# A change to a kernel

A Trainium2 kernel in raw Bass for eight cores. Each change is traced through the code before it is run; then its result is given, and at the end why.

## The inputs

From the reference program:

~~~python
kernel_name = 'mk_seq_postln_d1_jaxref_r8_28b925'
_drawn_inputs = setup_inputs
def setup_inputs(seed: int=0):
    np.random.seed(seed)
    _w = jnp.asarray
    def _L0_attn_setup():
        import math
        import jax, jax.numpy as jnp
        import numpy as np
        B, T, C, H = (8, 128, 128, 16)
        HD = C // H
        key = jax.random.key(seed)
        ks = jax.random.split(key, 7)
        return {'x': jax.random.normal(ks[0], (B, T, C), dtype=jnp.float32), 'Wattn': jax.random.normal(ks[1], (C, 3 * C), dtype=jnp.float32) * 0.02, 'battn': jax.random.normal(ks[2], (3 * C,), dtype=jnp.float32) * 0.02, 'Wproj': jax.random.normal(ks[3], (C, C), dtype=jnp.float32) * 0.02, 'bproj': jax.random.normal(ks[4], (C,), dtype=jnp.float32) * 0.02, 'embk': jax.random.normal(ks[5], (T, HD), dtype=jnp.float32) * 0.02, 'embv': jax.random.normal(ks[6], (T, HD), dtype=jnp.float32) * 0.02}
    _L0_attn_in = _L0_attn_setup()
    def _L0_ffn_setup():
        import jax, jax.numpy as jnp
        import numpy as np
        B, S, H, I, E_ROUTED, TOP_K = (8, 256, 128, 256, 8, 2)
        def _expert(x, Wg, Wu, Wd):
            return jax.nn.silu(x @ Wg.T) * (x @ Wu.T) @ Wd.T
        key = jax.random.key(seed)
        ks = jax.random.split(key, 9)
        s = 0.02
        return {'x': jax.random.normal(ks[0], (B, S, H), dtype=jnp.float32), 'Wg_s': jax.random.normal(ks[1], (I, H), dtype=jnp.float32) * s, 'Wu_s': jax.random.normal(ks[2], (I, H), dtype=jnp.float32) * s, 'Wd_s': jax.random.normal(ks[3], (H, I), dtype=jnp.float32) * s, 'Wg': jax.random.normal(ks[4], (E_ROUTED, I, H), dtype=jnp.float32) * s, 'Wu': jax.random.normal(ks[5], (E_ROUTED, I, H), dtype=jnp.float32) * s, 'Wd': jax.random.normal(ks[6], (E_ROUTED, H, I), dtype=jnp.float32) * s, 'Wr': jax.random.normal(ks[7], (E_ROUTED, H), dtype=jnp.float32) * s, 'rb': jnp.zeros((E_ROUTED,), dtype=jnp.float32)}
    _L0_ffn_in = _L0_ffn_setup()
    _d = {'L0_attn_x': _L0_attn_in['x'], 'L0_attn_Wattn': _L0_attn_in['Wattn'], 'L0_attn_battn': _L0_attn_in['battn'], 'L0_attn_Wproj': _L0_attn_in['Wproj'], 'L0_attn_bproj': _L0_attn_in['bproj'], 'L0_attn_embk': _L0_attn_in['embk'], 'L0_attn_embv': _L0_attn_in['embv'], 'L0_ffn_Wg_s': _L0_ffn_in['Wg_s'], 'L0_ffn_Wu_s': _L0_ffn_in['Wu_s'], 'L0_ffn_Wd_s': _L0_ffn_in['Wd_s'], 'L0_ffn_Wg': _L0_ffn_in['Wg'], 'L0_ffn_Wu': _L0_ffn_in['Wu'], 'L0_ffn_Wd': _L0_ffn_in['Wd'], 'L0_ffn_Wr': _L0_ffn_in['Wr'], 'L0_ffn_rb': _L0_ffn_in['rb']}
    _x0 = _d['L0_attn_x']
    _d['L0_attn_x'] = jax.random.normal(jax.random.fold_in(jax.random.key(seed), 1), (16, 256, 128), dtype=_x0.dtype)
    del _x0
    return _d
def setup_inputs(seed=0):
    import zlib
    import numpy as np
    out = dict(_drawn_inputs(seed))
    spreads = {'L0_ffn_rb': (0.0, 0.8)}
    factors = {'L0_attn_Wattn': 7.242,
     'L0_attn_battn': 8.0,
     'L0_attn_Wproj': 6.179,
     'L0_attn_bproj': 2.747,
     'L0_attn_embk': 8.0,
     'L0_attn_embv': 8.0,
     'L0_ffn_Wg_s': 6.703,
     'L0_ffn_Wu_s': 6.509,
     'L0_ffn_Wd_s': 6.449,
     'L0_ffn_Wg': 8.0,
     'L0_ffn_Wu': 8.0,
     'L0_ffn_Wd': 8.0,
     'L0_ffn_Wr': 8.0}
    for name, (base, spread) in spreads.items():
        noise = np.random.default_rng([zlib.crc32(name.encode()), seed]).standard_normal(out[name].shape)
        drawn = base * np.exp(spread * noise) if base else spread * noise
        out[name] = jnp.asarray(drawn.astype(out[name].dtype))
    for name, factor in factors.items():
        out[name] = (out[name] * factor).astype(out[name].dtype)
    return out
~~~

## The kernel

This version passes the check below. Parts that the changes do not touch are left out, as marked.

~~~python
from contextlib import ExitStack
import concourse.bass as bass
from concourse import mybir
ALU = mybir.AluOpType
ACT = mybir.ActivationFunctionType
AX = mybir.AxisListType
F32 = mybir.dt.float32
F16 = mybir.dt.float16
BF16 = mybir.dt.bfloat16
I32 = mybir.dt.int32
CORES = 8
P = 128
EPS = 1e-5
H = 16
# ... lines 15 to 22 left out
        self.half, self.root, self.prod, self.square = (work[:, i, :] for i in range(4))
# ... lines 24 to 28 left out
def layer_norm_step(nc, dve, chain, base, src, src_ready, w, step):
# ... lines 30 to 48 left out
    elif step == 6:
        nc.vector.scalar_tensor_tensor(out=w.square, in0=w.square, scalar=-5.0 / 3.0, in1=w.square, op0=ALU.add,
                                       op1=ALU.mult).then_inc(chain, 1)
    elif step == 7:
        for to in (w.root, w.prod):
            nc.vector.scalar_tensor_tensor(out=to, in0=w.square, scalar=1.25, in1=to, op0=ALU.add,
                                           op1=ALU.mult).then_inc(chain, 1)
    elif step == 8:
        nc.vector.tensor_tensor(w.square, w.prod, w.root, ALU.mult).then_inc(chain, 1)
        nc.vector.tensor_scalar(w.half, w.root, -1.5 ** 3, None, ALU.mult).then_inc(chain, 1)
    elif step == 9:
        nc.vector.scalar_tensor_tensor(out=w.root, in0=w.square, scalar=-2.0 / 3.0, in1=w.half, op0=ALU.add,
                                       op1=ALU.mult).then_inc(chain, 1)
def layer_norm_apply(nc, dve, root_ready, value, dst, src, w, done):
    dve.wait_ge(root_ready, value)
    for i in range(w.rows):
        nc.vector.tensor_scalar(dst[:, i, :], src[:, i, :], w.mean_var[:, i, 0:1], w.root[:, i:i + 1], ALU.subtract,
                                ALU.mult).then_inc(done, 1)
def attention_and_experts(nc, x, first, Wkv, xT1, bv, Wp, bp, ekrows, evrows, Wup, Wdn, WrT, rb,
                          ident_in, masks_in, quad_mask_in, seld_in, causal_in, tri_in, out):
    B, T, C = x.shape
    D = C // H
    REL = T - P
    G = T // 8
    PAIRS = G // 2
    SCALE = 1.0 / float(D) ** 0.5
    QUADS = H // 4
    E1, I = Wup.shape[2], Wup.shape[3]
    E = E1 - 1
    TILES = B * T // P
    CH = T // P
# ... lines 80 to 86 stand in the diff
    assert B == 2 and C == P and T == 2 * P and D == 8 and I == 2 * P
    ctx = ExitStack()
    with ctx:
        def sem(name):
            return ctx.enter_context(nc.semaphore(name))
        def sb(name, shape, dt):
            return ctx.enter_context(nc.sbuf_tensor(name, shape, dt))
        xTh = sb("xTh", [P, TILES * P], F16)
        xTl = sb("xTl", [P, TILES * P], F16)
        wuph = sb("wuph", [P, 2, E1, I], F16)
        wupl = sb("wupl", [P, 2, E1, I], F16)
        wdnh = sb("wdnh", [P, E1, 2, C], F16)
        wdnl = sb("wdnl", [P, E1, 2, C], F16)
# ... lines 100 to 102 left out
        tri = sb("tri", [P, E, E], F32)
        ident = sb("ident", [P, P], F32)
        wp = sb("wp", [P, C], F32)
        yT1 = [sb(f"yT1_{n}", [P, T], F32) for n in range(B)]
        sums = [sb(f"sums{n}", [P, G], F32) for n in range(B)]
        sums_turned = [sb(f"sums_turned{n}", [G, P], F32) for n in range(B)]
        rden = [sb(f"rden{n}", [P, T], F32) for n in range(B)]
        yT2 = [sb(f"yT2_{n}", [P, T], F32) for n in range(B)]
        xpb = [sb(f"xpb{n}", [P, 2, C], F32) for n in range(B)]
        ln = [LayerNorm(sb, f"ln{n}", CH) for n in range(B)]
        ln2 = [LayerNorm(sb, f"ln2_{c}", CH) for c in range(B)]
        eps_col = sb("eps_col", [P, 1], F32)
        std = sb("std", [P, CH], F32)
        root_warm = sb("root_warm", [P, 1], F32)
        silu_warm = sb("silu_warm", [P, 1], F32)
# ... lines 118 to 125 stand in the diff
        wr32 = sb("wr32", [P, E], F32)
        first_in = sb("first_in", [P, T + C + 2], F32)
        wkv = sb("wkv", [P, 2 * C], F32)
# ... lines 129 to 142 left out
        evw = sb("evw", [P, 2, 16, 8, D], F32)
# ... lines 144 to 147 left out
        quads = sb("quads", [P, QUADS * (G * 32 + 2 * T)], F16)
        q_quad = quads[:, 0:QUADS * G * 32].rearrange("p (q g c) -> p q g c", q=QUADS, g=G)
        q_spread, k_spread = (quads[:, at:at + QUADS * T].rearrange("p (q t) -> p q t", q=QUADS)
                              for at in (QUADS * G * 32, QUADS * (G * 32 + T)))
        q2rep = [sb("q2rep0", [P, H, T // 2], F16), sb("q2rep1", [P, H, T], F16)]
        q2 = [sb(f"q2_{m}", [P, G, P], F16) for m in range(B)]
        ks = [sb(f"ks{m}", [P, 2, T], F16) for m in range(B)]
        v1 = [sb(f"v1_{m}", [P, 2, H, 32], F32) for m in range(B)]
        nmax = sb("nmax", [P, G], F32)
# ... lines 157 to 166 stand in the diff
        by_unit = qbd[:, :, :, :].rearrange("p a g c -> p (a g c)").bitcast(F32)
        acc = [by_unit[:, TOK * c:TOK * (c + 1)].rearrange("p (i c) -> p i c", i=CH) for c in range(0, 2)]
        res = [by_unit[:, TOK * c:TOK * (c + 1)].rearrange("p (i c) -> p i c", i=CH) for c in range(2, 4)]
        sg = [by_unit[:, TOK * i:TOK * (i + 1)] for i in range(4, 4 + HELD)]
        hid = [by_unit[:, TOK * i:TOK * (i + 1)] for i in range(4 + HELD, 4 + 2 * HELD)]
        hidh, hidl = ([quads[:, TOK * i:TOK * (i + 1)] for i in range(at, at + KEPT)] for at in (0, KEPT))
        SEL = TB + [XB]
        GU, DB = TB + S[0:2], S[2:4]
        rows = XB[:, 0:2 * C].rearrange("p (i c) -> p i c", i=2)
        LG = XB[:, T:T + TILES * E]
        qd = [nc.dram_tensor(f"qd{m}", [2, D, H, (T // 2, T)[m]], F16, kind="Internal").ap() for m in range(B)]
# ... lines 178 to 192 stand in the diff
        bv_in = sem("bv_in")
        bp_in = sem("bp_in")
        masks_ready = sem("masks_ready")
        quad_mask_ready = sem("quad_mask_ready")
        seld_ready = sem("seld_ready")
        causal_ready = sem("causal_ready")
        ident_ready = sem("ident_ready")
        ek_in = sem("ek_in")
# ... lines 201 to 208 stand in the diff
        v_rest_ready = sem("v_rest_ready")
        nmax_ready = sem("nmax_ready")
# ... lines 211 to 216 stand in the diff
        k_ready = sem("k_ready")
        qhi_done = sem("qhi_done")
        qlo_done = sem("qlo_done")
# ... lines 220 to 239 left out
        tr_out_a = sem("tr_out_by_scalar")
        tr_out_v = sem("tr_out_by_vector")
        y_ready = sem("y_ready")
# ... lines 243 to 249 stand in the diff
        y1_back = [sem("y1_back0"), sem("y1_back1")]
        y2_back = [sem("y2_back0"), sem("y2_back1")]
        ln_chain = sem("ln_chain")
# ... lines 253 to 255 left out
        ysum_done = sem("ysum_done")
        yT_done = sem("yT_done")
        xpb_done = sem("xpb_done")
        proj_ready = sem("proj_ready")
        xturn_ready = sem("xturn_ready")
        xh_done = sem("xh_done")
# ... lines 262 to 267 stand in the diff
        up_ready = sem("up_ready")
        silu_done = sem("silu_done")
# ... lines 270 to 285 left out
        GROUPS = [(28, 1), (28, 0), (24, 1), (24, 0), (20, 1), (20, 0), (0, 0), (16, 1), (16, 0), (4, 0), (12, 0),
                  (8, 0)]
        SLOT = [[4, 5, 6, 7, 8, 9, 10, 11, 12, 13, None, None], [3, 4, 5, 6, 8, 9, 10, 11, 12, 13, None, None]]
        NG = len(GROUPS)
        PT1_LAST = 7
        BY_DVE = [[2, 4, 7, 9], [1, 3, 4, 5, 7, 9, 10]]
        BY_ACT = [[i for i in range(NG) if i not in by_dve] for by_dve in BY_DVE]
# ... lines 293 to 300 left out
        def y_bank(i, n):
            if i < 2:
                return bank(i, n)
            return bank(2 + i % 2, n) if n else TB[i % 2]
# ... lines 305 to 311 left out
        def group_out_wait(eng, n, g):
            done, by = (tr_out_a, BY_ACT) if g in BY_ACT[n] else (tr_out_v, BY_DVE)
            eng.wait_ge(done, sum(map(len, by[:n])) + count(g, by[n]))
# ... lines 315 to 334 left out
        def _(sp):
# ... lines 336 to 340 left out
            def spread_q(m):
                sp.wait_ge(q_spill[m], 32)
                src = qd[m].rearrange("a d h t -> (a d) (h t)")
                sp.dma_start(q2rep[m][:, :, :].rearrange("p h t -> p (h t)"),
                             src.unsqueeze(1).broadcast_to([2 * D, 8, src.shape[1]])).then_inc(q2rep_in[m], 16)
            def spill_quads(i, part_done, src, spilled):
                sp.wait_ge(*part_done)
                sp.dma_start(qk_by_channel[i].rearrange("a c t -> c a t"), src[:, :, :]).then_inc(spilled, 16)
# ... lines 349 to 357 left out
            def back_y1(n):
                sp.wait_ge(y1_spill[n], 16)
                sp.dma_start(yT1[n][:, :], by_channel(n)).then_inc(y1_back[n], 16)
# ... lines 361 to 364 left out
            def spread_rden(n):
                sp.wait_ge(rden_spill[n], 16)
                sp.dma_start(rden[n][:, :], rdend[n].unsqueeze(0).broadcast_to([D, H, T])).then_inc(y1_back[n], 16)
            def spill_y2(n):
                y_out_wait(sp, n, 2)
                y_out_wait(sp, n, 3)
                for quad in range(4):
                    at = slice(32 * quad, 32 * quad + 32)
# ... lines 373 to 382 stand in the diff
            sp.dma_start(masks[:, :, :].rearrange("p a s -> p (a s)"), masks_in).then_inc(masks_ready, 16)
            sp.dma_start(wkv[:, :], Wkv).then_inc(wkv_in, 16)
# ... lines 385 to 399 left out
            sp.dma_start(evw[:, :, :, :, :].rearrange("p b j r d -> p (b j r d)"), evrows).then_inc(ev_in, 16)
# ... lines 401 to 406 left out
            sp.dma_start(tri[:, :, :].rearrange("p a b -> p (a b)"), tri_in).then_inc(router_in, 16)
# ... lines 408 to 420 left out
            for c in range(B):
                sp.wait_ge(fin_done, (c + 1) * CH)
                sp.dma_start(o[:, c * CH:c * CH + CH, :], res[c][:, :, :]).then_inc(stored, 16)
            sp.wait_ge(stored, 16 * B)
        @block.gpsimd
        def _(pool):
            for base, width in ((0, P), (PB[G // 2], 2 * P)):
                by_group = prob[:, base:base + G // 2 * width].rearrange("p (g w) -> p g w", w=width)
                for part in range(2):
                    g = part * G // 4
                    nc.gpsimd.memset(by_group[:, g:g + G // 4, width - P + 8 * g + 16:width], 0.0).then_inc(prob_zeroed, 1)
            def residual(n):
# ... lines 433 to 478 stand in the diff
                                        ALU.subtract).then_inc(lo_done, 1)
            for n in range(B * UNITS):
                low(n)
        @block.tensor
        def _(pe):
            def keep_warm(times):
                for _ in range(times):
# ... lines 486 to 492 left out
            def project_v(m, bank_):
                for i in range(2):
                    last = nc.tensor.matmul(bank_[:, C * i:C * i + C], xTb[m][:, P * i:P * i + P], wv, start=True,
                                            stop=True)
                last.then_inc(v_ready, 1)
            def select(s):
# ... lines 499 to 502 left out
                for a in range(2):
                    pe.wait_ge((qbdh_v, qbdl_v)[a], min(s, 2) + 1)
                    last = nc.tensor.matmul(SEL[s][64 * a:64 * a + 64, :], seld[:, :],
# ... lines 506 to 522 left out
            def scores(n, o):
# ... lines 524 to 546 left out
                else:
                    for a in range(2):
                        for quad in range(QUADS):
                            at = slice(32 * quad, 32 * quad + 32)
                            nc.tensor.matmul(bank(o, n)[at, 256 * a:256 * a + W2], q_quad[:, quad, 2 * j + a, :],
                                             k_spread[:, quad, 0:W2], start=(a == 0), stop=False,
                                             skip_group_check=True, tile_position=(0, 32 * quad))
# ... lines 554 to 556 left out
                for a in range(2):
# ... lines 558 to 561 left out
                    nc.tensor.matmul(out_[:, s0:W2], qr, ekh[:, off + s0:off + W2], start=False, stop=False,
                                     skip_group_check=True)
                    nc.tensor.matmul(out_[:, s0:W2], qr, ekl[:, off + s0:off + W2], start=False, stop=False,
                                     skip_group_check=True)
                nc.tensor.matmul(bank(o, n)[:, :].rearrange("p (a w) -> p a w", a=2)[:, :, W2 - 16:W2],
                                 causal_sel[:, 0:P], causal_sel[:, P:P + 32].rearrange("p (a s) -> p a s", a=2),
                                 start=False, stop=True, skip_group_check=True).then_inc(score_ready, 1)
            def turn(n, i):
                g0, blk = GROUPS[i]
                done = 1 + max(ORDER.index(g0 // 2), ORDER.index(g0 // 2 + 1))
                pe.wait_ge(exp_done, n * PAIRS + done)
                if i >= 3:
                    group_out_wait(pe, n, i - 3)
# ... lines 575 to 578 left out
                for j in range(4):
                    at = PB[g0 + j] + P * blk
                    last = nc.tensor.transpose(TB[i % 3][:, P * j:P * j + P], prob[:, at:at + P], ident[:, :])
                last.then_inc(tr_ready, 1)
            def content(n, i, blk):
                if blk == 1:
                    group_out_wait(pe, n, PT1_LAST)
                    pe.wait_ge(exp_done, n * PAIRS + 13 + i)
                else:
                    group_out_wait(pe, n, BY_ACT[n][-1])
                    group_out_wait(pe, n, BY_DVE[n][-1])
                src = (pt1 if blk else pt0)[:, :].rearrange("p (g h t) -> p g h t", h=H, t=8)
                for jj in range(2):
                    for hq in range(4):
                        h = 4 * (2 * i + jj) + hq
                        o = bank(i, n)[32 * hq:32 * hq + 32, T * jj + P * blk:T * jj + T]
                        last = nc.tensor.matmul(o, v1[n][:, blk, h, :], src[:, :, h, :],
                                                start=(jj == 0 and blk == 1), stop=(blk == 0),
# ... lines 597 to 622 stand in the diff
            def project_out(n):
                if n == 0:
                    pe.wait_ge(v_done, 2)
# ... lines 626 to 629 left out
                pe.wait_ge(yT_done, n + 1)
                for i in range(2):
                    last = nc.tensor.matmul(XB[:, C * i:C * i + C], yT1[n][:, P * i:P * i + P], wp[:, :], start=(i == 0),
                                            stop=True, skip_group_check=True)
                last.then_inc(proj_ready, 1)
            def turn_rows(n):
                pe.wait_ge(x1_done, 2 * n + 2)
                for i in range(2):
                    last = nc.tensor.transpose(XB[:, P * i:P * i + P], acc[n][:, i, :], ident[:, :])
                last.then_inc(xturn_ready, 1)
# ... lines 640 to 680 left out
            turn(0, NG - 1)
# ... lines 682 to 684 left out
            content(0, 0, 0)
            content(0, 1, 0)
            turn_sums(0)
# ... lines 688 to 695 stand in the diff
                        turn(1, i)
            content(1, 0, 1)
            turn(1, NG - 2)
# ... lines 699 to 712 stand in the diff
                if u == 0:
                    pe.wait_ge(xl_done, c + 1)
                if n >= HELD:
                    pe.wait_ge(hid_done, n - HELD + 1)
                elif n == 2:
                    pe.wait_ge(sums_out, 2)
                elif n >= len(TB):
# ... lines 720 to 728 left out
            def down(n):
# ... lines 730 to 732 left out
                elif n >= 2:
                    pe.wait_ge(acc_done, (n - 1 if n < B * E1 - 1 else n - 3) * CH)
# ... lines 735 to 738 left out
                for half in range(2):
                    pe.wait_ge(hi_done, 2 * n + half + 1)
                    pe.wait_ge(lo_done, 2 * n + half + 1)
                    for i in range(CH):
                        hh, hl = (t[(2 * n + half) % KEPT][:, P * i:P * i + P] for t in (hidh, hidl))
                        o = down_bank(n)[:, P * i:P * i + P]
                        nc.tensor.matmul(o, hh, wdnh[:, e, half, :], start=(half == 0 and i == 0), stop=False,
                                         skip_group_check=True)
                        nc.tensor.matmul(o, hh, wdnl[:, e, half, :], start=False, stop=False, skip_group_check=True)
                        end = nc.tensor.matmul(o, hl, wdnh[:, e, half, :], start=False, stop=(half == 1),
                                               skip_group_check=True)
# ... lines 750 to 767 left out
        def _(act):
            def bias_q(m):
# ... lines 770 to 772 left out
                nc.scalar.activation(qs[m][:, 0, :], XB[:, 0:T], ACT.Identity, bias=bqk_col[:, 0:1]).then_inc(qhi_done, 1)
            def bias_k(m, kb):
                act.wait_ge(k_ready, m + 1)
                nc.scalar.activation(ks[m][:, 0, :], kb, ACT.Identity, bias=bks_col[:, 0:1]).then_inc(khi_done, 1)
            def exps(n, o):
                j = ORDER[o]
                act.wait_ge(max_done, n * PAIRS + o + 1)
                if n and o in (0, 12):
                    act.wait_ge(tr_ready, n * NG - (2 if o == 0 else 0))
                W2 = 16 * (j + 1)
                for a in range(2):
                    g = 2 * j + a
                    last = nc.scalar.activation(prob[:, PB[g]:PB[g] + W2], bank(o, n)[:, 256 * a:256 * a + W2],
                                                ACT.Exp, bias=nmax[:, g:g + 1], accum_out=sums[n][:, g:g + 1])
                last.then_inc(exp_done, 1)
            def turned(n, i):
                g0, blk = GROUPS[i]
                act.wait_ge(tr_ready, n * NG + i + 1)
                dst = pt1[:, P * (g0 - G // 2):P * (g0 - G // 2) + 512] if blk else pt0[:, P * g0:P * g0 + 512]
                nc.scalar.activation(dst, TB[i % 3][:, :], ACT.Copy).then_inc(tr_out_a, 1)
            def take_y(n, i):
                y_ready_wait(act, n, i)
                if i == 0:
                    if n:
                        act.wait_ge(y1_spill[n - 1], 16)
                    nc.scalar.activation(z1[:, 0:2, :], bank(0, n)[:, :], ACT.Copy).then_inc(y_out_a, 1)
                else:
# ... lines 800 to 808 stand in the diff
                nc.scalar.activation(sums_turned[n][:, :], TB[2][0:G, 0:P], ACT.Copy).then_inc(sums_out, 1)
            def rows_hi(n):
                act.wait_ge(xturn_ready, n + 1)
                nc.scalar.activation(xTh[:, n * T:n * T + T], XB[:, 0:T], ACT.Copy).then_inc(xh_done, 1)
# ... lines 813 to 819 stand in the diff
            bias_q(0)
            act.wait_ge(bks_ready, 1)
# ... lines 822 to 825 left out
            for n in range(B):
# ... lines 827 to 870 left out
        def _(dve):
# ... lines 872 to 893 left out
            def quads(first_quad):
                dve.wait_ge(q_spread_in, 4 * 16)
                dve.wait_ge(quad_mask_ready, 16)
                for quad in range(first_quad, first_quad + 2):
                    nc.vector.tensor_tensor(*by_quad_head(quad), ALU.mult).then_inc(quad_v, 1)
            def q_by_token(m, p):
                dve.wait_ge(q2rep_in[m], 16)
                nc.vector.tensor_tensor(*by_token(m, p), ALU.mult).then_inc(q2_done, 1)
            def take_selected(s):
                g = G - 4 * (s + 1)
                dve.wait_ge(sel_ready, s + 1)
                nc.vector.tensor_tensor(q2[0][:, g:g + 4, :], SEL[s][:, :].rearrange("p (g c) -> p g c", g=4),
                                        masks[:, 1, :].unsqueeze(1).broadcast_to([P, 4, P]), ALU.mult).then_inc(sel_done, 1)
            def maxima(n, o):
# ... lines 908 to 910 left out
                nc.vector.tensor_reduce(nmax[:, 2 * j:2 * j + 2],
                                        bank(o, n)[:, :].rearrange("p (a w) -> p a w", a=2)[:, :, 0:W2],
                                        AX.X, ALU.max, negate=True).then_inc(max_done, 1)
            def turned(n, i):
                g0, blk = GROUPS[i]
                dve.wait_ge(tr_ready, n * NG + i + 1)
                dst = pt1[:, P * (g0 - G // 2):P * (g0 - G // 2) + 512] if blk else pt0[:, P * g0:P * g0 + 512]
                nc.vector.tensor_copy(dst, TB[i % 3][:, :]).then_inc(tr_out_v, 1)
            def take_y(n, i):
                y_ready_wait(dve, n, i)
                if i == 1:
                    if n:
                        dve.wait_ge(y1_spill[n - 1], 16)
                    nc.vector.tensor_copy(z1[:, 2:4, :], bank(1, n)[:, :].rearrange("p (j t) -> p j t", j=2)).then_inc(y_out_v, 1)
                else:
# ... lines 926 to 943 stand in the diff
                    dve.wait_ge(xpb_done, n + 1)
                    nc.vector.tensor_tensor(xpb[n][:, :, :], rows, xpb[n][:, :, :], ALU.add).then_inc(residual_done, 1)
                elif step <= LayerNorm.STEPS:
                    layer_norm_step(nc, dve, ln_chain, n * ln[0].count(), xpb[n], lambda i: (residual_done, n + 1), ln[n],
                                    step - 1)
# ... lines 949 to 954 left out
            def add_bias(c):
                dve.wait_ge(logit_ready, c + 1)
                nc.vector.tensor_tensor(logit[:, c * CH:c * CH + CH, :],
                                        LG[:, E * CH * c:E * CH * (c + 1)].rearrange("p (t e) -> p t e", e=E),
                                        rb_bc[:, :].unsqueeze(1).broadcast_to([P, CH, E]), ALU.add).then_inc(logit_done, 1)
            nc.vector.memset(warm[:, :], 0.0).then_inc(warm_ready, 1)
            for c in range(B):
                nc.vector.memset(weight[c][:, :, 0:1], 1.0).then_inc(ones_done, 1)
            nc.vector.memset(eps_col[:, :], EPS).then_inc(eps_ready, 1)
            nc.vector.memset(nmax[:, :], 0.0).then_inc(nmax_ready, 1)
            for m in range(B):
                nc.vector.memset(v1[m][:, :, :, D:32], 0.0).then_inc(v_rest_ready, 1)
            nc.vector.memset(ekl[64:P, :], 0.0).then_inc(ek_ready, 1)
            dve.wait_ge(xT_in[0], 16)
            nc.vector.tensor_scalar(bks_col[:, :], bqk_col[:, 1:2], SCALE, None, ALU.mult).then_inc(bks_ready, 1)
            dve.wait_ge(wkv_in, 16)
            nc.vector.tensor_scalar(wk, wk, SCALE, None, ALU.mult).then_inc(wk_scaled, 1)
# ... lines 972 to 1030 left out
            def hidden(n):
# ... lines 1032 to 1034 left out
                nc.vector.tensor_tensor(hid[n % HELD][:, :], sg[n % HELD][:, :], GU[n % HELD][:, TOK:2 * TOK],
                                        ALU.mult).then_inc(hid_done, 1)
            def add(n):
                c, e = n // E1, n % E1
                dve.wait_ge(down_ready, n + 1)
                if e == 0:
                    dve.wait_ge(rank_chain, (c + 1) * RANK)
                    dve.wait_ge(ones_done, 2)
                    dve.wait_ge(x1_done, 2 * c + 2)
                for i in range(CH):
                    if e:
                        dve.wait_ge(acc_done, (n - 1) * CH + i + 1)
                    nc.vector.scalar_tensor_tensor(out=acc[c][:, i, :], in0=down_bank(n)[:, P * i:P * i + P],
                                                   scalar=weight[c][:, i, e:e + 1], in1=acc[c][:, i, :],
                                                   op0=ALU.mult, op1=ALU.add).then_inc(acc_done, 1)
            def rank_step(c, step):
                mine = gate[:, c * CH:c * CH + CH, :].unsqueeze(3).broadcast_to([P, CH, E, E])
# ... lines 1052 to 1082 stand in the diff
                                    lambda i: (acc_done, (c + 1) * SUMS - CH + i + 1), ln2[c], step)
                else:
                    layer_norm_apply(nc, dve, ln2_chain, (c + 1) * ln2[0].count(), res[c], acc[c], ln2[c], fin_done)
            def between(n, slot):
                c, e = n // E1, n % E1
                at = 3 * e + slot
                if at == 1:
                    add_bias(c)
                if 4 <= at < 4 + RANK:
# ... lines 1092 to 1130 left out
def kernel(L0_attn_x, L0_attn_Wattn, L0_attn_battn, L0_attn_Wproj, L0_attn_bproj, L0_attn_embk,
# ... lines 1132 to 1138 left out
    B, T, C = x.shape
    mine = B // CORES
    E = L0_ffn_Wr.shape[0]
    bqkv = f(L0_attn_battn)
    last = L0_attn_embk.shape[0] - 1
# ... lines 1144 to 1162 left out
    tri = np.broadcast_to(np.tril(np.ones((E, E), np.float32), -1).reshape(1, -1), (128, E * E))
# ... lines 1164 to 1182 left out
~~~

## The check

Each version is built for the chip and then run in the instruction-level simulator with its race detector on. The run must end, and the outputs must be finite and agree with the reference within bounds. A version can fail by a data race, a semaphore race, a deadlock, NaN or inf, wrong values, a read of memory that it has not written, or a refusal by the build. The simulator fills memory that was never written with NaN and refuses most reads of bytes that still belong to an earlier tile. The race detector takes semaphore waits and drains, with what follows from them, as order. Queue order serves between TensorE's matmuls and transposes, except in the row-tile case below; on another engine it does not order a compute instruction's write after an earlier compute instruction's read, whatever the distance. It also counts as data races, when nothing orders them, two engines on one PSUM bank and 32-partition quadrant, reads included; two matmuls from different row tiles of one tiling mode into one bank and quadrant; and two Pool instructions in which different Q7 cores both read or both write the same 16 partitions, the cores being counted from each operand's start partition. A wait on an engine's compute instruction covers its earlier compute instructions. Most reads of SBUF or PSUM bytes last written under another tensor's name are refused, padding included.

## Change 1, to the kernel above

~~~diff
--- before.py
+++ after.py
@@ -80,7 +80,7 @@
     TOK = T
     UNITS = 2 * E1
     SUMS = E1 * CH
-    RANK = 8
+    RANK = 5
     LAG, KEPT = 4, 10
     HELD = 5
     FLUSH = 1
@@ -118,8 +118,8 @@
         logit = sb("logit", [P, TILES, E], F32)
         half_turn = sb("half_turn", [P, TILES, E], F32)
         gate = sb("gate", [P, TILES, E], F32)
-        gt = sb("gt", [P, CH, E, E], F32)
-        eq = sb("eq", [P, CH, E, E], F32)
+        ahead = sb("ahead", [P, CH, E, 2, E], F32)
+        gt, eq = (ahead[:, :, :, i, :] for i in range(2))
         rank = sb("rank", [P, CH, E], F32)
         weight = [sb(f"weight{c}", [P, CH, E1], F32) for c in range(B)]
         w32 = sb("w32", [P, 2, E1 * I], F32)
@@ -157,10 +157,10 @@
         WB = [P * (g // (G // 2) + 1) for g in range(G)]
         PB = [sum(WB[:g]) for g in range(G)]
         prob = sb("prob", [P, sum(WB)], F32)
-        pt0 = sb("pt0", [P, G * P], F32)
-        pt1 = sb("pt1", [P, G * P // 2], F32)
+        pt = sb("pt", [P, (G + G // 2) * P], F32)
+        pt0, pt1 = pt[:, 0:G * P], pt[:, G * P:(G + G // 2) * P]
         z1 = sb("z1", [P, H // 4, T], F32)
-        z2 = sb("z2", [P, H, 4, 16], F32)
+        z2 = sb("z2", [P, H, 2 * 4, 8], F32)
         S = [ctx.enter_context(nc.psum_tensor(f"S{i}", [P, 512], F32)) for i in range(4)]
         TB = [ctx.enter_context(nc.psum_tensor(f"TB{i}", [P, 512], F32)) for i in range(3)]
         XB = ctx.enter_context(nc.psum_tensor("XB", [P, 512], F32))
@@ -178,15 +178,19 @@
         qk_by_channel = [nc.dram_tensor(f"{name}_by_channel", [2, P, T], F16, kind="Internal").ap() for name in "qk"]
         y1d = [nc.dram_tensor(f"y1d{n}", [H // 4, P, T], F32, kind="Internal").ap() for n in range(B)]
         rdend = [nc.dram_tensor(f"rdend{n}", [H, T], F32, kind="Internal").ap() for n in range(B)]
-        Z2_ROW = H * 4 * 16
-        Y2_BLOCK = 32 * Z2_ROW + 4 * 16
+        Z2_ROW = H * 2 * 4 * 8
+        Y2_BLOCK = 32 * Z2_ROW + 4 * 8
         y2d = [nc.dram_tensor(f"y2d{n}", [4, Y2_BLOCK], F32, kind="Internal").ap() for n in range(B)]
         def by_channel(n):
             src = y1d[n][0, 0, 0:1]
             return bass.AP(tensor=src.tensor, offset=src.offset, ap=[[T, D], [32 * T, H], [1, T]])
-        def own_windows(n, half):
-            src = y2d[n][2 * half, 0:1]
-            return bass.AP(tensor=src.tensor, offset=src.offset, ap=[[4 * 16, D * H], [D * Z2_ROW + 16, 8], [1, 16]])
+        def own_windows(n, a, half):
+            src = y2d[n][2 * a, 4 * 8 * half:4 * 8 * half + 1]
+            return bass.AP(tensor=src.tensor, offset=src.offset, ap=[[2 * 4 * 8, D * H], [D * Z2_ROW + 8, 8], [1, 8]])
+        def by_window(y):
+            return y[:, :].rearrange("p (w a j) -> p a w j", a=2, j=8)
+        def turned_windows(y):
+            return y[:, :].rearrange("p (a w j) -> p a w j", a=2, j=8)
         xT_in = [sem("first_in"), sem("xT1_in")]
         xb_in = [sem("xb_in0"), sem("xb_in1")]
         wkv_in = sem("wkv_in")
@@ -201,8 +205,6 @@
         ev_in = sem("ev_in")
         wp_in = sem("wp_in")
         w32_in = sem("w32_in")
-        wup_hi_in = [sem("wup_hi_in0"), sem("wup_hi_in1")]
-        wdn_hi_in = sem("wdn_hi_in")
         router_in = sem("router_in")
         warm_ready = sem("warm_ready")
         prob_zeroed = sem("prob_zeroed")
@@ -211,6 +213,7 @@
         bks_ready = sem("bks_ready")
         wk_scaled = sem("wk_scaled")
         ek_ready = sem("ek_ready")
+        w_hi_done = sem("w_hi_done")
         w_lo_done = sem("w_lo_done")
         wr_done = sem("wr_done")
         q_ready = sem("q_ready")
@@ -243,7 +246,7 @@
         y_out_a = sem("y_out_by_scalar")
         y_out_v = sem("y_out_by_vector")
         y1_spill = [sem("y1_spill0"), sem("y1_spill1")]
-        y2_spill = [[sem(f"y2_spill{n}_{half}") for half in range(2)] for n in range(B)]
+        y2_spill = [[sem(f"y2_spill{n}_{a}") for a in range(2)] for n in range(B)]
         sums_ready = sem("sums_ready")
         sums_out = sem("sums_out")
         rden_spill = [sem("rden_spill0"), sem("rden_spill1")]
@@ -262,6 +265,7 @@
         xl_done = sem("xl_done")
         logit_ready = sem("logit_ready")
         logit_done = sem("logit_done")
+        half_turned = sem("half_turned")
         gate_done = sem("gate_done")
         rank_chain = sem("rank_chain")
         ones_done = sem("ones_done")
@@ -373,10 +377,12 @@
                     sp.dma_start(y2d[n][quad, 0:32 * Z2_ROW].rearrange("(p f) -> p f", p=32),
                                  z2[at, :, :, :].rearrange("p h w j -> p (h w j)")).then_inc(y2_spill[n][quad // 2], 16)
             def back_y2(n):
-                for half in range(2):
-                    sp.wait_ge(y2_spill[n][half], 32)
-                    sp.dma_start(yT2[n][:, P * half:P * half + P].rearrange("p (w j) -> p w j", j=16),
-                                 own_windows(n, half)).then_inc(y2_back[n], 16)
+                for a in range(2):
+                    sp.wait_ge(y2_spill[n][a], 32)
+                    for half in range(2):
+                        at = P * a + T // 4 * half
+                        sp.dma_start(yT2[n][:, at:at + T // 4].rearrange("p (w j) -> p w j", j=8),
+                                     own_windows(n, a, half)).then_inc(y2_back[n], 16)
             def load_xb(n):
                 sp.dma_start(xb[n][:, :, :], x[n].rearrange("(i p) c -> p i c", p=P)).then_inc(xb_in[n], 16)
             sp.dma_start(first_in[:, :], first).then_inc(xT_in[0], 16)
@@ -433,46 +439,37 @@
                 pool.wait_ge(xb_in[n], 16)
                 nc.gpsimd.tensor_tensor(xpb[n][:, :, :], xb[n][:, :, :],
                                         bp_bc[:, :].unsqueeze(1).broadcast_to([P, 2, C]), ALU.add).then_inc(xpb_done, 1)
-            def low_half(i, hi, lo):
+            def split_weights(i, hi, lo):
                 pool.wait_ge(w32_in, 16 * (i + 1))
+                nc.gpsimd.tensor_copy(hi, w32[:, i % 2, :]).then_inc(w_hi_done, 1)
+                pool.wait_ge(w_hi_done, i + 1)
                 nc.gpsimd.tensor_tensor(lo, w32[:, i % 2, :], hi, ALU.subtract).then_inc(w_lo_done, 1)
             def load_weights(i, src):
                 if i >= 2:
                     pool.wait_ge(w_lo_done, i - 1)
                 pool.dma_start(w32[:, i % 2, :], src).then_inc(w32_in, 16)
-            def load_up():
-                load_weights(0, Wup[:, 0, :, :].rearrange("p e i -> p (e i)"))
-                for w in range(2):
-                    pool.dma_start(wuph[:, w, :, :].rearrange("p e i -> p (e i)"),
-                                   Wup[:, w, :, :].rearrange("p e i -> p (e i)")).then_inc(wup_hi_in[w], 16)
-                    if w == 0:
-                        load_weights(1, Wup[:, 1, :, :].rearrange("p e i -> p (e i)"))
             pool.wait_ge(k_spread_in, 4 * 16)
             pool.wait_ge(q2rep_in[1], 16)
             pool.wait_ge(ev_in, 16)
-            load_up()
+            for w in range(2):
+                load_weights(w, Wup[:, w, :, :].rearrange("p e i -> p (e i)"))
             pool.wait_ge(bp_in, 16)
             residual(0)
             pool.wait_ge(q2_done, 2 + len(PIECES))
-            pool.wait_ge(wup_hi_in[0], 16)
-            low_half(0, wuph[:, 0, :, :].rearrange("p e i -> p (e i)"),
-                     wupl[:, 0, :, :].rearrange("p e i -> p (e i)"))
+            split_weights(0, wuph[:, 0, :, :].rearrange("p e i -> p (e i)"),
+                          wupl[:, 0, :, :].rearrange("p e i -> p (e i)"))
             pool.wait_ge(router_in, 3 * 16)
             nc.gpsimd.tensor_copy(wrh[:, :], wr32[:, :]).then_inc(wr_done, 1)
             residual(1)
             pool.wait_ge(wr_done, 1)
             nc.gpsimd.tensor_tensor(wrl[:, :], wr32[:, :], wrh[:, :], ALU.subtract).then_inc(wr_done, 1)
-            pool.wait_ge(wup_hi_in[1], 16)
-            low_half(1, wuph[:, 1, :, :].rearrange("p e i -> p (e i)"),
-                     wupl[:, 1, :, :].rearrange("p e i -> p (e i)"))
-            pool.wait_ge(y2_back[0], 32)
-            pool.dma_start(wdnh[:, :, :, :].rearrange("p e a c -> p (e a c)"),
-                           Wdn.rearrange("p e a c -> p (e a c)")).then_inc(wdn_hi_in, 16)
+            split_weights(1, wuph[:, 1, :, :].rearrange("p e i -> p (e i)"),
+                          wupl[:, 1, :, :].rearrange("p e i -> p (e i)"))
+            pool.wait_ge(y2_back[0], 4 * 16)
             load_weights(2, Wdn.rearrange("p e a c -> p (e a c)"))
-            pool.wait_ge(wdn_hi_in, 16)
             pool.wait_ge(x1_done, 2)
-            low_half(2, wdnh[:, :, :, :].rearrange("p e a c -> p (e a c)"),
-                     wdnl[:, :, :, :].rearrange("p e a c -> p (e a c)"))
+            split_weights(2, wdnh[:, :, :, :].rearrange("p e a c -> p (e a c)"),
+                          wdnl[:, :, :, :].rearrange("p e a c -> p (e a c)"))
             def low(n):
                 pool.wait_ge(hi_done, n + 1)
                 nc.gpsimd.tensor_tensor(hidl[n % KEPT][:, :], hid[n % HELD][:, :], hidh[n % KEPT][:, :],
@@ -597,26 +594,25 @@
                                                 skip_group_check=True, tile_position=(0, 32 * hq))
                 if blk == 0:
                     last.then_inc(y_ready, 1)
-            def relative(n, i, blk):
-                p0 = pt0[:, :].rearrange("p (b tt a h t) -> p b tt a h t", b=2, a=2, h=H, t=8)
-                p1 = pt1[:, :].rearrange("p (tt a h t) -> p tt a h t", a=2, h=H, t=8)
-                if blk and n:
+            def relative(n, i):
+                p0 = pt[:, 0:G * P].rearrange("p (b w a h t) -> p b w a h t", b=2, a=2, h=H, t=8)
+                early = pt[:, :].rearrange("p (b w a h t) -> p b w a h t", b=3, a=2, h=H, t=8)
+                group_out_wait(pe, n, BY_ACT[n][-1])
+                group_out_wait(pe, n, BY_DVE[n][-1])
+                if n:
                     pe.wait_ge(exp_done, n * PAIRS + 13 + i)
-                elif blk:
-                    group_out_wait(pe, n, NG - 3 + i % 2)
-                for jj in range(8):
-                    j = 8 * (i - 2) + jj
-                    for half in range(blk, 2):
-                        for u in range(2):
-                            w = slice(4 * u, 4 * u + 4)
-                            at = 64 * half + 32 * u
-                            lhs = evw[:, 1 - (half - blk), 15 - j, w, :].rearrange("p r d -> p (r d)")
-                            src = p1[:, w, j // 8, :, j % 8] if blk else p0[:, half, w, j // 8, :, j % 8]
-                            last = nc.tensor.matmul(y_bank(i, n)[at:at + 32, 4 * H * jj:4 * H * (jj + 1)], lhs, src,
-                                                    start=(jj == 0 and half == blk), stop=(blk == 0),
-                                                    skip_group_check=True, tile_position=(0, at))
-                if blk == 0:
-                    last.then_inc(y_ready, 1)
+                for jj in range(4):
+                    j = 4 * (i - 2) + jj
+                    tiles = [(a, u, slice(4 * u, 4 * u + 4), 64 * a + 32 * u) for a in range(2) for u in range(2)]
+                    for a, u, w, at in tiles:
+                        lhs = evw[:, 1, 15 - 8 * a - j, w, :].rearrange("p r d -> p (r d)")
+                        nc.tensor.matmul(y_bank(i, n)[at:at + 32, P * jj:P * jj + P], lhs, early[:, 0:3:2, w, a, :, j],
+                                         start=(jj == 0), stop=False, skip_group_check=True, tile_position=(0, at))
+                    for a, u, w, at in tiles:
+                        lhs = evw[:, 0, 15 - 8 * a - j, w, :].rearrange("p r d -> p (r d)")
+                        last = nc.tensor.matmul(y_bank(i, n)[at:at + 32, P * jj + 4 * H:P * jj + P], lhs, p0[:, 1, w, a, :, j],
+                                                start=False, stop=True, skip_group_check=True, tile_position=(0, at))
+                last.then_inc(y_ready, 1)
             def turn_sums(n):
                 pe.wait_ge(rden_done, n + 1)
                 nc.tensor.transpose(TB[2][0:G, 0:P], sums[n][:, :], ident[:, :]).then_inc(sums_ready, 1)
@@ -688,8 +684,7 @@
             pe.wait_ge(ev_in, 16)
             for o in range(2, PAIRS):
                 if o < len(Y_ORDER):
-                    relative(0, o, 1)
-                    relative(0, o, 0)
+                    relative(0, o)
                 scores(1, o)
                 for i in range(NG):
                     if SLOT[1][i] == o:
@@ -699,14 +694,12 @@
             content(1, 1, 1)
             turn(1, NG - 1)
             project_out(0)
-            relative(1, 2, 1)
-            relative(1, 3, 1)
             content(1, 0, 0)
             content(1, 1, 0)
             turn_sums(1)
-            relative(1, 2, 0)
+            relative(1, 2)
             turn_rows(0)
-            relative(1, 3, 0)
+            relative(1, 3)
             def up(c, u):
                 e, half = u // 2, u % 2
                 n = c * UNITS + u
@@ -800,9 +793,9 @@
                     if n:
                         for half in range(2):
                             act.wait_ge(y2_spill[n - 1][half], 32)
-                    j0 = 8 * (i - 2)
-                    nc.scalar.activation(z2[:, :, :, j0:j0 + 8].rearrange("p h t j -> p j t h"),
-                                         y_bank(i, n)[:, :].rearrange("p (j t h) -> p j t h", j=8, t=4),
+                    j0 = 4 * (i - 2)
+                    nc.scalar.activation(z2[:, :, :, j0:j0 + 4].rearrange("p h w j -> p j w h"),
+                                         y_bank(i, n)[:, :].rearrange("p (j w h) -> p j w h", j=4, w=8),
                                          ACT.Copy).then_inc(y_out_a, 1)
             def take_sums(n):
                 act.wait_ge(sums_ready, n + 1)
@@ -813,7 +806,10 @@
             def gates(c):
                 act.wait_ge(logit_done, c + 1)
                 nc.scalar.activation(half_turn[:, c * CH:c * CH + CH, :], logit[:, c * CH:c * CH + CH, :], ACT.Tanh,
-                                     scale=0.5).then_inc(gate_done, 1)
+                                     scale=0.5).then_inc(half_turned, 1)
+                act.wait_ge(half_turned, c + 1)
+                nc.scalar.activation(gate[:, c * CH:c * CH + CH, :], half_turn[:, c * CH:c * CH + CH, :], ACT.Copy,
+                                     scale=0.5, bias=0.5).then_inc(gate_done, 1)
             act.wait_ge(nmax_ready, 1)
             nc.scalar.activation(nmax[:, 0:1], nmax[:, 0:1], ACT.Exp)
             act.wait_ge(xT_in[0], 16)
@@ -926,18 +922,20 @@
                     if n:
                         for half in range(2):
                             dve.wait_ge(y2_spill[n - 1][half], 32)
-                    j0 = 8 * (i - 2)
-                    nc.vector.tensor_copy(z2[:, :, :, j0:j0 + 8].rearrange("p h t j -> p j t h"),
-                                          y_bank(i, n)[:, :].rearrange("p (j t h) -> p j t h", j=8, t=4)).then_inc(y_out_v, 1)
+                    j0 = 4 * (i - 2)
+                    nc.vector.tensor_copy(z2[:, :, :, j0:j0 + 4].rearrange("p h w j -> p j w h"),
+                                          y_bank(i, n)[:, :].rearrange("p (j w h) -> p j w h", j=4, w=8)).then_inc(y_out_v, 1)
             def invert(n):
                 dve.wait_ge(exp_done, (n + 1) * PAIRS)
                 nc.vector.reciprocal(sums[n][:, :], sums[n][:, :]).then_inc(rden_done, 1)
             def normalise(n):
                 dve.wait_ge(y1_back[n], 32)
-                dve.wait_ge(y2_back[n], 32)
-                nc.vector.tensor_tensor(yT2[n][:, :], yT1[n][:, :], yT2[n][:, :], ALU.add).then_inc(ysum_done, 1)
+                dve.wait_ge(y2_back[n], 4 * 16)
+                nc.vector.tensor_tensor(turned_windows(yT2[n]), by_window(yT1[n]), turned_windows(yT2[n]),
+                                        ALU.add).then_inc(ysum_done, 1)
                 dve.wait_ge(ysum_done, n + 1)
-                nc.vector.tensor_tensor(yT1[n][:, :], yT2[n][:, :], rden[n][:, :], ALU.mult).then_inc(yT_done, 1)
+                nc.vector.tensor_tensor(by_window(yT1[n]), turned_windows(yT2[n]), by_window(rden[n]),
+                                        ALU.mult).then_inc(yT_done, 1)
             def first_norm_step(n, step):
                 if step == 0:
                     dve.wait_ge(proj_ready, n + 1)
@@ -1052,31 +1050,22 @@
                 other = gate[:, c * CH:c * CH + CH, :].unsqueeze(2).broadcast_to([P, CH, E, E])
                 if step == 0:
                     dve.wait_ge(gate_done, c + 1)
-                    nc.vector.tensor_scalar(gate[:, c * CH:c * CH + CH, :], half_turn[:, c * CH:c * CH + CH, :], 0.5, 0.5,
-                                            ALU.mult, ALU.add).then_inc(rank_chain, 1)
+                    nc.vector.tensor_tensor(gt, other, mine, ALU.is_gt).then_inc(rank_chain, 1)
                 elif step == 1:
-                    dve.wait_ge(rank_chain, c * RANK + 1)
-                    nc.vector.tensor_tensor(gt[:, :, :, :], other, mine, ALU.is_gt).then_inc(rank_chain, 1)
+                    nc.vector.tensor_tensor(eq, other, mine, ALU.is_equal).then_inc(rank_chain, 1)
                 elif step == 2:
-                    nc.vector.tensor_tensor(eq[:, :, :, :], other, mine, ALU.is_equal).then_inc(rank_chain, 1)
+                    dve.wait_ge(rank_chain, c * RANK + 2)
+                    nc.vector.tensor_tensor(eq, eq, tri[:, :, :].unsqueeze(1).broadcast_to([P, CH, E, E]),
+                                            ALU.mult).then_inc(rank_chain, 1)
                 elif step == 3:
                     dve.wait_ge(rank_chain, c * RANK + 3)
-                    nc.vector.tensor_tensor(eq[:, :, :, :], eq[:, :, :, :],
-                                            tri[:, :, :].unsqueeze(1).broadcast_to([P, CH, E, E]),
-                                            ALU.mult).then_inc(rank_chain, 1)
+                    nc.vector.tensor_reduce(rank[:, :, :], ahead[:, :, :, :, :].rearrange("p t e k f -> p t e (k f)"), AX.X,
+                                            ALU.add).then_inc(rank_chain, 1)
                 elif step == 4:
                     dve.wait_ge(rank_chain, c * RANK + 4)
-                    nc.vector.tensor_tensor(gt[:, :, :, :], gt[:, :, :, :], eq[:, :, :, :], ALU.add).then_inc(rank_chain, 1)
-                elif step == 5:
-                    dve.wait_ge(rank_chain, c * RANK + 5)
-                    nc.vector.tensor_reduce(rank[:, :, :], gt[:, :, :, :], AX.X, ALU.add).then_inc(rank_chain, 1)
-                elif step == 6:
-                    dve.wait_ge(rank_chain, c * RANK + 6)
-                    nc.vector.tensor_scalar(rank[:, :, :], rank[:, :, :], 1.5, None, ALU.is_lt).then_inc(rank_chain, 1)
-                elif step == 7:
-                    dve.wait_ge(rank_chain, c * RANK + 7)
-                    nc.vector.tensor_tensor(weight[c][:, :, 1:E1], rank[:, :, :], gate[:, c * CH:c * CH + CH, :],
-                                            ALU.mult).then_inc(rank_chain, 1)
+                    nc.vector.scalar_tensor_tensor(out=weight[c][:, :, 1:E1], in0=rank[:, :, :], scalar=1.5,
+                                                   in1=gate[:, c * CH:c * CH + CH, :], op0=ALU.is_lt,
+                                                   op1=ALU.mult).then_inc(rank_chain, 1)
             def finish_step(c, step):
                 if step < LayerNorm.STEPS:
                     layer_norm_step(nc, dve, ln2_chain, c * ln2[0].count(), acc[c],
~~~

### Trace

**Step 1. The diff, hunk by hunk.**
- RANK goes from 8 to 5. `gt` and `eq` become slices of `ahead`.
- `pt0` and `pt1` become slices of `pt`. `z2` becomes [P, 16, 8, 8].
- `Y2_BLOCK`, `own_windows`, `by_window` and `turned_windows` set a new y2 layout.
- Semaphores: `wup_hi_in` and `wdn_hi_in` go; `w_hi_done` and `half_turned` come.
- `back_y2` issues four DMAs. Pool makes the high weights itself.
- `relative` merges its two phases, and its calls for n=1 move later.
- `take_y`, `gates`, `normalise` and `rank_step` are rewritten.

**Step 2. Space.** `ahead` holds 2·8·2·8 = 256 floats, as `gt` and `eq` together did. `pt` is 48·128 floats, equal to the old pair. `z2` stays at 1024. SBUF use does not change.

**Step 3. Columns of `relative`.** `pt` splits as b=3, w=8, a=2, h=16, t=8, which is 6144. Slice `0:3:2` takes b=0 (tokens 0..127, key block 0) and b=2 (`pt1`, tokens 128..255, key block 1). Both cases used `evw[:, 1, ...]` before: `1 - (half - blk)` is 1 for (0,0) and (1,1). Case (1,0) used index 0, and the second loop uses `evw[:, 0]` with `p0[:, 1, ...]` into columns `P*jj + 64`. Token offset 8a+j gives row `15 - 8a - j`: 15 at a=0, j=0; 4 at a=1, j=3; 0 at a=1, j=7. Moving operands have 2·4·16 = 128 and 64 columns, equal to their outputs.

**Step 4. Written bits.** At jj=0 the first loop starts once in each of quadrants 0, 32, 64 and 96, writing columns 0..127. Could a later start erase one? Each start lies in its own quadrant, and the Trainium skill's PSUM page limits the clear to the bank by the quadrants written. At jj=1 the bits of 128..255 are clear, so the matmul overwrites; the second loop adds at 192..255. jj=3 ends at 511, so the bank is full. Columns 0..63 of each jj never see `stop=True`. `scores` also stops only its last 16 columns per half, and by the PSUM page `last_mm` has no effect. All tiles use row position 0 with K=128, so only column tiles differ.

**Step 5. Waits of `relative`.** For n=0 the removed wait named groups 9 and 10, the last users of TB[0] and TB[1]. The new waits name the last of `BY_ACT[0]`, 11, and of `BY_DVE[0]`, 9. Group 10 belongs to ACT before 11, so both banks are drained and all of `pt` is written. For n=1, i=2 waits exp_done 31 and i=3 waits 32, as before, with group waits 11 and 10 covering `pt`. `y_ready` still rises in order content 0, content 1, relative 2, relative 3.

Can `turned(1, 0)` overwrite `pt1` too soon? At o=3 PE issues `relative(0,3)`, `scores(1,3)`, then `turn(1,0)`; the copy waits that turn's `tr_ready`, and matmuls complete in order. Lines 575 to 578, where a y wait for TB would stand, are left out.

**Step 6. Drain to z2.** A bank reads as j=4, w=8, h=16, where w is 4b + w'. `z2[:, :, :, j0:j0+4]` permuted to (j, w, h) has the same shape. j0 is 0 and 4, so the halves are disjoint. Partition 64a+32u belongs to quad 2a+u, and the spill increments `y2_spill[n][quad // 2]`, which is index a.

**Step 7. DRAM windows.** A z2 row has 1024 elements. Partition step 64 over 128 walks h by 64 and d by 1024. A window steps 8·1024 for r and 8 for w', 8200. Four windows make 32800, exactly `Y2_BLOCK` = 32768 + 32, so window 4 starts at the next quad's row 0. Half adds 32, the b offset. The highest index in a quad is 32 + 8128 + 24600 + 7 = 32767, so the unwritten padding is not read. The last window of all lands at 65567 of the two blocks' 65600.

**Step 8. Return and `normalise`.** Destinations start at 0, 64, 128 and 192, giving order (a, half·8+w, j). `turned_windows` reads (a, 16, 8); `by_window` takes token 16w+8a+j from `yT1` and `rden`. These agree. Four DMAs bring `y2_back` to 64; Pool and DVE both wait 64, the total. In-place operands use identical patterns, and the overwrite of `yT1` follows `ysum_done`.

**Step 9. Weights.** Copy i waits w32_in 16(i+1), increments `w_hi_done`, and the subtract waits i+1. Thus `w_lo_done` also covers the high half. Load 2 waits w_lo_done 1, after both reads of slot 0. Operands are 2304 wide, fp32 to fp16, all from partition 0. Could wait w32_in 16 be met by load 1? Both loads are in flight on the Pool queue. The Trainium skill warns against sharing such a semaphore in general, so a small doubt stays. PE's weight waits are left out.

**Step 10. Gates.** Tanh increments `half_turned`; the Copy waits c+1 and writes `gate` as 0.5x+0.5, with immediate scale and bias. The skill's ScalarE page allows immediates for both. `gate_done` still rises once per c, now after the gate itself.

**Step 11. Rank.** Steps 0 and 1 write disjoint slices. Step 2 waits 5c+2, step 3 waits 5c+3 and sums gt plus masked eq over 16 adjacent elements, step 4 waits 5c+4 and forms (rank<1.5)·gate. The sum equals the old one.

For c=1, step 0 rewrites `gt`, read by c=0's reduce, and the old wait of c·RANK+1 is gone. Does anything else order it? `add(0)` on DVE waits rank_chain 5, covering all c=0 steps. Step 0 of c=1 sits at n=10, slot 1. The calling loop is left out, but `down(2)` waits for `add(0)`, so `add(0)` likely stands well before. `add` reads weights after (c+1)·5.

**Step 12. Weighing.** No certain fault was found. The riskiest new access is c=1's write of `gt` after the c=0 reduce; `dve.wait_ge(rank_chain, (c + 1) * RANK)` in `add(0)` closes it. Smaller doubts are the Copy with a bias and the hidden users of the removed semaphores. The forecast is a pass.

Verdict before the run: it passes the check (chance of passing: 82 in 100).

### Result

The version failed with a semaphore race.

~~~text
SemaphoreRace: Pool (I-150) waits for semaphore $115 w32_in >= 16, which can be met by Pool (I-144) (incremented it to 16) and also by Pool (I-145) (incremented it to 32): on hardware the wait may pass after either.
~~~

## Why change 1 failed

Another version passed the same check. Against the failing version:

~~~diff
--- before.py
+++ after.py
@@ -204,7 +204,7 @@
         ek_in = sem("ek_in")
         ev_in = sem("ev_in")
         wp_in = sem("wp_in")
-        w32_in = sem("w32_in")
+        w32_in = [sem(f"w32_in{i}") for i in range(3)]
         router_in = sem("router_in")
         warm_ready = sem("warm_ready")
         prob_zeroed = sem("prob_zeroed")
@@ -440,14 +440,14 @@
                 nc.gpsimd.tensor_tensor(xpb[n][:, :, :], xb[n][:, :, :],
                                         bp_bc[:, :].unsqueeze(1).broadcast_to([P, 2, C]), ALU.add).then_inc(xpb_done, 1)
             def split_weights(i, hi, lo):
-                pool.wait_ge(w32_in, 16 * (i + 1))
+                pool.wait_ge(w32_in[i], 16)
                 nc.gpsimd.tensor_copy(hi, w32[:, i % 2, :]).then_inc(w_hi_done, 1)
                 pool.wait_ge(w_hi_done, i + 1)
                 nc.gpsimd.tensor_tensor(lo, w32[:, i % 2, :], hi, ALU.subtract).then_inc(w_lo_done, 1)
             def load_weights(i, src):
                 if i >= 2:
                     pool.wait_ge(w_lo_done, i - 1)
-                pool.dma_start(w32[:, i % 2, :], src).then_inc(w32_in, 16)
+                pool.dma_start(w32[:, i % 2, :], src).then_inc(w32_in[i], 16)
             pool.wait_ge(k_spread_in, 4 * 16)
             pool.wait_ge(q2rep_in[1], 16)
             pool.wait_ge(ev_in, 16)
~~~

`load_weights(0, ...)` and `load_weights(1, ...)` now go out back to back, and both increment `w32_in` by 16. Between them and the wait of `split_weights(0, ...)`, no printed Pool wait covers load 0. `pool.wait_ge(w32_in, 16 * (i + 1))` with i=0 asks for 16, which either load can supply. The message says this of I-144, I-145 and the wait I-150. Only `load_weights` increments `w32_in`, and only `split_weights(0, ...)` waits for 16, so these are load 0, load 1 and that wait.

The earlier passing kernel also had both loads on one semaphore, but Pool issued load 0, then the high-half DMA of `wuph`. It waited `pool.wait_ge(wup_hi_in[0], 16)` before `low_half(0, ...)`. Queue order between DMAs does not by itself make a later DMA's write come after an earlier one's. But the DMA page says that each engine's semaphore write lands after its earlier writes, and that a Pool DMA raises its semaphore from all 16 engines, so the wait for the high-half DMA, issued after load 0 on the same queue, covered load 0 too. The change removed that DMA and its wait.

The repair's `w32_in = [sem(f"w32_in{i}") for i in range(3)]`, `then_inc(w32_in[i], 16)` and `pool.wait_ge(w32_in[i], 16)` give each load its own count. This cures the race.

A chip could be harmed (not run): the DMA page reports stale reads when two DMAs in flight share a semaphore, since early completions of the second fill the count. The copy and subtract would then read unfinished bytes of `w32` slot 0.

The trace in hindsight. The forecast was wrong. Step 9 asked the deciding question, "Could wait w32_in 16 be met by load 1?", and answered that the loads' "increments and the wait's value are unaltered by the diff, and the check accepted that sequence, where the old high-half wait did not order load 0".

The loads' increments and the wait's value were unaltered by the diff, but the sequence was not. The removed `load_up` issued load 0, then the DMA incrementing `wup_hi_in[0]`, then load 1, and the removed `pool.wait_ge(wup_hi_in[0], 16)` stood before `low_half(0, ...)`. It was wrong that this wait did not order load 0, and the check's acceptance of the old sequence does not carry over to the new one. In the new code the wait for 16 follows two issued increments totalling 32, with nothing singling out the first.

Step 9 also cited the DMA page's warning about sharing a semaphore and left it as "a small doubt". Step 12 then dropped it, listing the Copy with a bias and hidden users of removed semaphores instead.

To carry over. When a change removes a DMA and the wait on its semaphore, check again the waits on the DMAs around it. If two loads in flight then share one semaphore, a wait for 16 does not identify the first, unless another wait already covers the first, or the second's increment is ordered after the first's or after the wait.
